# A change to a kernel

A Trainium2 kernel in raw Bass. Each change is traced through the code before it is run; then its result is given, and at the end why.

## The inputs

The reference program's inputs, by name, type and shape:

~~~text
x: float32 [16, 256, 128]
ctx_768: float32 [16, 64, 96]
mask_1x1xSxS2_bk0: bool [1, 1, 256, 64]
g_xattn: float32 [4]
g_ffn: float32 [4]
L0_xattn_Wq: float32 [128, 512]
L0_xattn_Wk: float32 [96, 512]
L0_xattn_Wv: float32 [96, 512]
L0_xattn_Wo: float32 [512, 128]
L0_xattn_bo: float32 [128]
L0_ffn_gate_w: float32 [8, 128]
L0_ffn_down_w: float32 [8, 64, 128]
L0_ffn_down_b: float32 [8, 64]
L0_ffn_up_w: float32 [8, 128, 64]
L0_ffn_up_b: float32 [8, 128]
L1_xattn_wq: float32 [128, 128]
L1_xattn_bq: float32 [128]
L1_xattn_wk: float32 [96, 128]
L1_xattn_bk: float32 [128]
L1_xattn_wv: float32 [96, 128]
L1_xattn_bv: float32 [128]
L1_xattn_wo: float32 [128, 128]
L1_xattn_bo: float32 [128]
L1_ffn_router_w: float32 [128, 8]
L1_ffn_router_b: float32 [8]
L1_ffn_we_gate: float32 [8, 128, 128]
L1_ffn_we_up: float32 [8, 128, 128]
L1_ffn_we_down: float32 [8, 128, 128]
L2_xattn_Wq: float32 [128, 1024]
L2_xattn_Wk: float32 [96, 1024]
L2_xattn_Wv: float32 [96, 1024]
L2_xattn_Wo: float32 [1024, 128]
L2_xattn_bo: float32 [128]
L2_ffn_gate_w: float32 [8, 128]
L2_ffn_gate_bias: float32 [8]
L2_ffn_w1: float32 [8, 128, 128]
L2_ffn_w3: float32 [8, 128, 128]
L2_ffn_w2: float32 [8, 128, 128]
L2_ffn_sw1: float32 [256, 128]
L2_ffn_sw3: float32 [256, 128]
L2_ffn_sw2: float32 [128, 256]
L3_xattn_ln_gamma: float32 [128]
L3_xattn_ln_beta: float32 [128]
L3_xattn_Wq: float32 [128, 1024]
L3_xattn_Wkv: float32 [96, 2048]
L3_xattn_Wo: float32 [1024, 128]
L3_xattn_bo: float32 [128]
L3_ffn_clip_x: float32 [1]
L3_ffn_clip_down: float32 [1]
L3_ffn_w_gate: float32 [352, 128]
L3_ffn_w_up: float32 [352, 128]
L3_ffn_w_down: float32 [128, 352]
~~~

## The kernel

This version passes the check below. Parts that the changes do not touch are left out, as marked.

~~~python
from contextlib import ExitStack
import concourse.bass as bass
from concourse import mybir
F32 = mybir.dt.float32
BF16 = mybir.dt.bfloat16
F32R = mybir.dt.float32r
U8 = mybir.dt.uint8
ALU = mybir.AluOpType
ACT = mybir.ActivationFunctionType
AX = mybir.AxisListType
ds = bass.ds
P = 128
BATCHES = 16
SEQ = 256
D = 128
KEYS = 64
DC = 96
TILES = BATCHES * SEQ // P
BANK = 512
# ... lines 20 to 25 left out
NEG = -1e30
BIG = 3e38
class Layer:
    def __init__(self, l, H, dh, K, before):
        self.l, self.H, self.dh, self.K, self.scale = l, H, dh, K, dh ** -0.5
        self.C = H // 2
        self.halves = H * KEYS // BANK
        self.wchunks = H * dh // P
        self.tile0 = TILES * l
        self.half0 = TILES * sum(b.halves for b in before)
        self.fill0 = BATCHES * sum(b.halves for b in before)
        self.small = dh < KEYS
        self.gfill0 = BATCHES * sum(b.halves for b in before if not b.small)
        self.prep0 = sum(b.wchunks for b in before)
        self.mn0 = sum(b.H // 8 for b in before)
ATTN = []
for _l, (_heads, _dh, _rows) in enumerate([(8, 64, DC), (16, 8, DC + 1), (16, 64, DC), (16, 64, DC)]):
    ATTN.append(Layer(_l, _heads, _dh, _rows, ATTN[:]))
FIRST, LAST = -5, 36
OPENING = (-5, -4, -3)
OPENING_EXPERT = {0: -5, 2: -4, 4: -3}
class Signals:
# ... lines 48 to 53 stand in the diff
        self.f0_loaded = sem("f0_loaded")
        self.f1_loaded = sem("f1_loaded")
        self.f2_loaded = sem("f2_loaded")
        self.f3_loaded = sem("f3_loaded")
        self.consts_made = sem("consts_made")
        self.consts2 = sem("consts2")
        self.tg_made = sem("tg_made")
        self.ctxT_done = sem("ctxT_done")
        self.ctxT_evac = sem("ctxT_evac")
        self.ctx_ones = sem("ctx_ones")
        self.wt_done = sem("wt_done")
        self.wt_evac = sem("wt_evac")
        self.mn_done = sem("mn_done")
        self.m_evac = sem("m_evac")
        self.n_evac = sem("n_evac")
        self.kvm_made = sem("kvm_made")
        self.kT_done = sem("kT_done")
        self.wq1_copied = sem("wq1_copied")
        self.q1_done = sem("q1_done")
        self.q1_evac = sem("q1_evac")
        self.kbd_made = sem("kbd_made")
        self.q_round = sem("q_round")
        self.bq_made = sem("bq_made")
        self.mask_made = sem("mask_made")
# ... lines 78 to 145 left out
        self.sig_exp = sem("sig_exp")
# ... lines 147 to 189 left out
def link(eng, sm, count):
    def step_done(ins):
        count[0] += 1
        ins.then_inc(sm, 1)
        eng.wait_ge(sm, count[0])
    return step_done
def flamingo_program(nc, io):
    with ExitStack() as ctx:
# ... lines 198 to 201 left out
        def sem(name):
            return ctx.enter_context(nc.semaphore(name))
        S = [ps("S0", [P, 1024]), ps("S1", [P, 1024])]
        PT = ps("PT", [P, 1024])
        GV = ps("GV", [P, BANK])
        OX = ps("OX", [P, BANK])
        halves = lambda t: (t[:, 0:BANK], t[:, BANK:2 * BANK])
        m_banks = [halves(PT), halves(S[0])]
        n_banks = [(GV[:, :], OX[:, :]), halves(S[1])]
# ... lines 211 to 221 left out
        ctx_in = arena[:, 8192:8192 + 8 * DC].rearrange("p (n d) -> p n d", n=8)
        wv_in = sb("wv_in", [P, 1024])
        wo_in = sb("wo_in", [P, 1024])
        hid3 = arena[:, :].rearrange("p (c t) -> p c t", c=3)
        wT = arena[:, 4096:4096 + 8 * 322].rearrange("p (c k) -> p c k", c=8)
        M = sb("M", [P, 16, D])
# ... lines 228 to 234 left out
        gates_in = sb("gates_in", [P, 8])
        tg = sb("tg", [P, 8])
        bo_in = sb("bo_in", [P, 4, D])
        add_row = sb("add_row", [P, D])
        ln_g = sb("ln_g", [P, 1])
        ln_b = sb("ln_b", [P, 1])
        bq_in = sb("bq_in", [P, 1])
        hmask = sb("hmask", [P, 16])
        bq_scaled = sb("bq_scaled", [P, 1])
        kvm = arena[:, 0:16 * (DC + 1)].rearrange("p (h k) -> p h k", h=16)
        kT = M[:, 0:8, :].rearrange("p h d -> p (h d)")
        wq1 = M[:, 8, :]
        qT = sb("qT", [P, 2, P])
        mask_in = sb("mask_in", [P, 2, KEYS], U8)
        mask_f = sb("mask_f", [P, 2, KEYS])
        mask_add = sb("mask_add", [P, 2, KEYS], BF16)
        mask_row = sb("mask_row", [P, 2])
# ... lines 252 to 268 left out
        gw_in = sb("gw_in", [8, 2, D])
# ... lines 270 to 273 left out
        router_b = sb("router_b", [P, 8])
        gbias = sb("gbias", [P, 8])
# ... lines 276 to 308 left out
        clip_in = sb("clip_in", [P, 2])
        sig = sb("sig", [P, 2])
# ... lines 311 to 327 left out
        stored = [s.out_stored0, s.out_stored1]
        ffn_tiles = {1: 8, 2: 10}
        k0 = {1: 0, 2: GROUPS * 8}
        x_tok = io["x"].rearrange("b (h p) d -> p (b h) d", p=P)
        out_tok = io["out"].rearrange("b (h p) d -> p (b h) d", p=P)
        block = ctx.enter_context(nc.Block())
        @block.sync
# ... lines 335 to 355 stand in the diff
                    sp.wait_ge(s.mn_done, a.mn0)
                if l == 2:
                    sp.wait_ge(s.wq1_copied, 1)
                w = a.H * a.dh
                nm = ["Wq", "Wk", "Wv", "Wo"] if l != 1 else ["wq", "wk", "wv", "wo"]
                sp.dma_start(wq_in[:, 0:w], io[f"L{l}_xattn_{nm[0]}"]).then_inc(s.attn_w_loaded, 16)
                if l == 3:
                    sp.dma_start(wk_in[0:DC, 0:w], io["L3_xattn_Wkv"][:, 0:w]).then_inc(s.attn_w_loaded, 16)
                    sp.dma_start(wv_in[0:DC, 0:w], io["L3_xattn_Wkv"][:, w:2 * w]).then_inc(s.attn_w_loaded, 16)
                else:
                    sp.dma_start(wk_in[0:DC, 0:w], io[f"L{l}_xattn_{nm[1]}"]).then_inc(s.attn_w_loaded, 16)
                    sp.dma_start(wv_in[0:DC, 0:w], io[f"L{l}_xattn_{nm[2]}"]).then_inc(s.attn_w_loaded, 16)
                sp.dma_start(wo_in[:, 0:w].rearrange("p (c n) -> p c n", n=D),
                             io[f"L{l}_xattn_{nm[3]}"].rearrange("(c p) n -> p c n", p=P)).then_inc(s.attn_w_loaded, 16)
# ... lines 370 to 378 stand in the diff
            load(upb_in[:, :], io["L0_ffn_up_b"], s.f0_loaded)
            load(db_in[:, :], io["L0_ffn_down_b"].rearrange("(j e) c -> j (e c)", e=2), s.f0_loaded)
            for n, w in enumerate(("we_gate", "we_up", "we_down")):
                load(moe1[:, n, :, :], io["L1_ffn_" + w].rearrange("e d f -> d e f"), s.f1_loaded)
            load(router_w[:, :], io["L1_ffn_router_w"], s.f1_loaded)
            for n, w in enumerate(("w1", "w3", "w2")):
                load(moe2_in[:, n, 0:8, :], io["L2_ffn_" + w].rearrange("e f d -> f e d"), s.f2_loaded)
            load(moe2_in[:, 0, 8:10, :], io["L2_ffn_sw1"].rearrange("(e f) d -> f e d", f=P), s.f2_loaded)
            load(moe2_in[:, 1, 8:10, :], io["L2_ffn_sw3"].rearrange("(e f) d -> f e d", f=P), s.f2_loaded)
            load(moe2_in[:, 2, 8:10, :], io["L2_ffn_sw2"].rearrange("d (e f) -> d e f", f=P), s.f2_loaded)
            for n, w in enumerate(("w_gate", "w_up")):
                load(q_in[:, n, 0:2, :], io["L3_ffn_" + w][0:256, :].rearrange("(c p) d -> p c d", p=P), s.f3_loaded)
                load(q_in[0:96, n, 2, :], io["L3_ffn_" + w][256:352, :], s.f3_loaded)
            load(q_in[:, 2, :, :].rearrange("p c i -> p (c i)")[:, 0:352], io["L3_ffn_w_down"], s.f3_loaded)
            for a in ATTN[1:]:
                attention_weights(a)
            for g in range(GROUPS):
                sp.wait_ge(s.y_done, g + 1)
                sp.dma_start(out_tok[:, 4 * g:4 * g + 4, :], x[:, 4 * g:4 * g + 4, :]).then_inc(stored[g % 2], 16)
            for n in range(2):
                sp.wait_ge(stored[n], 16 * (GROUPS // 2))
        W_LOADS = [64, 160, 224, 288]
        @block.gpsimd
        def _(pool):
# ... lines 403 to 421 left out
            def attention(a):
                steps_of_layer = sum(TILES * (1 if b.l != 3 else 6) for b in ATTN[:a.l])
                per = 6 if a.l == 3 else 1
                def step(t, r, i, between=None):
# ... lines 426 to 432 left out
                    if is_tile(n):
                        j = r
                        done(pool, s.mv_done, a.tile0 + n)
                        pool.tensor_tensor(rstd[:, j, 0:1], mv[:, j, 1:2], eps[:, :], ALU.add).then_inc(s.rstd_step, 1)
# ... lines 437 to 439 left out
                        else:
# ... lines 441 to 446 left out
                            pool.tensor_tensor(rstd[:, j, 3:4], rstd[:, j, 3:4], eps[:, :], ALU.add).then_inc(s.rstd_step, 1)
# ... lines 448 to 452 left out
                    if is_tile(n):
                        done(pool, s.mv2_done, a.tile0 + n)
                        pool.tensor_tensor(rstd2[:, q, 0:1], mv2[:, q, 1:2], eps[:, :], ALU.add).then_inc(s.rstd2_step, 1)
# ... lines 456 to 458 left out
                    if is_tile(n):
                        done(pool, s.zinv_done, a.tile0 + n)
                        pr = probs[:, (r + 1) % 4, 0:a.H * KEYS].rearrange("p (h k) -> p h k", h=a.H)
                        z = zinv[:, (r + 1) % 2, 0:a.H].unsqueeze(2).to_broadcast([P, a.H, KEYS])
# ... lines 463 to 479 left out
            def moe_splits(l):
                E, K0 = ffn_tiles[l], k0[l]
                pool.wait_ge(s.xnT_copied, TILES * l)
                for g in range(2):
                    split_tokens(l, g, slice(g, g + 1))
# ... lines 485 to 489 left out
            step = attention(ATTN[0])
# ... lines 491 to 501 left out
            for g in range(2):
                split_tokens(0, g, slice(g, g + 1))
            pool.wait_ge(s.g_done, ATTN[1].gfill0)
# ... lines 505 to 511 left out
            pool.wait_ge(s.m_evac, ATTN[2].mn0)
            pool.wait_ge(s.mn_done, ATTN[2].mn0)
            step = attention(ATTN[1])
# ... lines 515 to 517 left out
            qround = link(pool, s.q_round, [0])
            pool.wait_ge(s.q_step, Q3["inverses"])
            for n in range(9):
                m = n if n < 6 else 6
                w = q_in[:, n // 3, n % 3, :]
                qround(pool.tensor_scalar(w, w, q_inv[:, m:m + 1], MAGIC, ALU.mult, ALU.add))
            qa = q_in[:, :, :, :].rearrange("p a c d -> p (a c d)")
            qround(pool.tensor_scalar(qa, qa, -MAGIC, QMAX, ALU.add, ALU.min))
            qround(pool.tensor_scalar(qa, qa, -QMAX - 1.0, None, ALU.max))
            step = attention(ATTN[2])
# ... lines 528 to 530 left out
            step = attention(ATTN[3])
# ... lines 532 to 542 left out
            def add_y(g, r):
                done(pool, s.y_mul, g)
                pool.tensor_tensor(x[:, ds(4 * g, 4), :], y[:, r, :, :], x[:, ds(4 * g, 4), :], ALU.add).then_inc(s.y_done, 1)
            for r in range(2):
                add_y(r, r)
            with pool.Fori(1, 4) as i:
                for r in range(2):
# ... lines 550 to 561 stand in the diff
                    n = a.prep0 + c
                    act.wait_ge(s.wt_done, n + 1)
                    act.activation(wT[:, c, 0:P + 2 * K], wT_bank(c)[:, 0:P + 2 * K], ACT.Copy).then_inc(s.wt_evac, 1)
                if between:
                    between()
                if a.small:
                    for q in range(2):
                        act.wait_ge(s.kT_done, q + 1)
                        act.activation(kT[:, BANK * q:BANK * q + BANK], S[0][:, BANK * q:BANK * q + BANK], ACT.Copy).then_inc(s.m_evac, 1)
                for q in range(a.H // 8):
                    act.wait_ge(s.mn_done, a.mn0 + q + 1)
                    for out, banks, sm, func, scale in ((M, m_banks[q], s.m_evac, ACT.Copy, a.scale),
                                                        (N, n_banks[q], s.n_evac, ACT.Identity, tg[0:K, a.l:a.l + 1])):
                        if out is M and a.small:
                            continue
                        by_parity = out[0:K, 8 * q:8 * q + 8, :].rearrange("p (c e) d -> p e c d", e=2)
                        for e in range(2):
                            ins = act.activation(by_parity[:, e, :, :], banks[e][0:K, :].rearrange("p (c d) -> p c d", d=D), func, scale=scale)
                        ins.then_inc(sm, 1)
            def attention(a):
                routed, rt0 = a.l in (1, 2), TILES * (a.l - 1)
                def step(t, r, i, between=None):
                    n = t + 1
                    if is_tile(n):
                        done(act, s.sub_done, a.tile0 + n)
                        pr = probs[:, (r + 1) % 4, 0:a.H * KEYS]
                        act.activation(pr, pr, ACT.Exp).then_inc(s.exp_done, 1)
                    n = t + 3
                    if is_tile(n):
# ... lines 591 to 595 left out
                        if a.l == 3:
                            act.activation(dst, OX[:, 0:P], ACT.Identity, scale=ln_g[:, :], bias=ln_b[:, :]).then_inc(s.xT_evac, 1)
# ... lines 598 to 608 left out
                    def filled(k):
                        if r % 2 == 1:
                            pair, kk = i + (r + 5) // 4, k + (a.halves if r == 1 else 0)
                            if a.small or not is_pair(pair):
# ... lines 613 to 635 left out
                    if a.small and is_tile(t + 3):
                        done(act, s.q1_done, t + 3)
                        done(act, s.scores_done, a.tile0 + t + 1)
                        act.activation(qT[:, (r + 3) % 2, :], GV[:, 0:P], ACT.Identity, scale=a.scale, bias=bq_scaled[:, :]).then_inc(s.q1_evac, 1)
                    if between:
                        between()
                    filled(a.halves - 1)
                    if routed and is_tile(t - 3):
# ... lines 644 to 650 stand in the diff
            for q in range(2):
                act.wait_ge(s.w0_done, q + 1)
                dst = w_high[:, UP0:UP0 + BANK] if q == 0 else w0[:, 4:8, :].rearrange("p j n -> p (j n)")
                act.activation(dst, S[0][:, BANK * q:BANK * q + BANK], ACT.Copy).then_inc(s.w0_evac, 1)
            act.wait_ge(s.gwT_done, 1)
            act.activation(gw_db[:, :], GV[:, 0:20], ACT.Copy).then_inc(s.gwT_evac, 1)
            act.wait_ge(s.f0_logits, 1)
            act.activation(lg[0:16, 0, :], OX[0:16, 0:8], ACT.Copy, scale=1.0 / SEQ).then_inc(s.f0_lg, 1)
            act.wait_ge(s.route_step, ROUTE["exp0_ready"])
            act.activation(ra[0:16, 0, :], lg[0:16, 1, :], ACT.Exp).then_inc(s.f0_exp, 1)
            prep(ATTN[1])
# ... lines 662 to 697 left out
            step1 = attention(ATTN[1])
            opening(step1)
            steps(act, step1)
            def second_exp():
                act.wait_ge(s.route_step, ROUTE["exp1_ready"])
                act.activation(r2[:, :], r1[:, :], ACT.Exp).then_inc(s.route_exp, 1)
            prep(ATTN[2], second_exp)
            step2 = attention(ATTN[2])
# ... lines 706 to 713 left out
            act.activation(ra[:, :, :], lg[:, :, :], ACT.Exp).then_inc(s.route_exp, 1)
            prep(ATTN[3])
            step3 = attention(ATTN[3])
# ... lines 717 to 724 left out
            def gate3(g):
                act.activation(xnT[:, ds(g * BANK, BANK)], xnT[:, ds(g * BANK, BANK)], ACT.Identity,
                               scale=sx[:, 1:2], bias=magic[:, :]).then_inc(s.x_scaled, 1)
# ... lines 728 to 734 left out
            def silu_of(g, c):
# ... lines 736 to 738 left out
                act.activation(silu3[:, c, :], src, ACT.Silu, scale=gscale[:, c:c + 1]).then_inc(s.silu3_done, 1)
# ... lines 740 to 756 left out
            def scale_h2(g):
                hv = hid3[:, 2, g * BANK:(g + 1) * BANK]
                act.activation(hv, hv, ACT.Identity, scale=sx[:, 3:4], bias=magic[:, :]).then_inc(s.h2_scaled, 1)
# ... lines 760 to 763 left out
                act.activation(hq[:, g % 2, :, :], hid3[:, :, g * BANK:(g + 1) * BANK], ACT.Identity, bias=neg_magic[:, :]).then_inc(s.hq_made, 1)
            act.wait_ge(s.q3_step, Q3["h_scale"])
            scale_h2(0)
            for g in range(GROUPS):
                if g + 1 < GROUPS:
                    scale_h2(g + 1)
                integers_h(g)
# ... lines 771 to 784 stand in the diff
                dve.tensor_scalar(add_row[:, :], bo_in[:, a.l, :], tg[:, a.l:a.l + 1], 1.0 / a.H, ALU.mult, ALU.mult).then_inc(s.add_row_made, 1)
                dve.wait_ge(s.add_row_made, 2 * a.l + 1)
                row = N[DC:DC + 1, 0:a.H, :]
                bias = add_row[DC:DC + 1, :].unsqueeze(1).to_broadcast([1, a.H, D])
                if a.small:
                    dve.wait_ge(s.n_evac, a.mn0 + a.H // 8)
                    dve.tensor_tensor(row, row, bias, ALU.add).then_inc(s.add_row_made, 1)
                else:
                    dve.tensor_copy(row, bias).then_inc(s.add_row_made, 1)
            def attention(a):
                H = a.H
                W = H * KEYS
                def tokens(n):
                    return x[:, ds(n, 1), :].rearrange("p a d -> p (a d)")
                def step(t, r, i, between=None):
                    if is_tile(t - 1):
                        T, xt = a.tile0 + t - 1, tokens(t - 1)
                        dve.wait_ge(s.out_done, T + 1)
                        if a.l == 3:
                            dve.scalar_tensor_tensor(out=xt, in0=OX[:, 2 * P:3 * P], scalar=mask_row[:, (r + 1) % 2:(r + 1) % 2 + 1], in1=xt,
                                                     op0=ALU.add, op1=ALU.add).then_inc(s.x_done, 1)
                        else:
                            dve.tensor_tensor(xt, OX[:, 2 * P:3 * P], xt, ALU.add).then_inc(s.x_done, 1)
# ... lines 808 to 817 left out
                    if a.l == 3 and is_tile(t - 3):
                        dve.wait_ge(s.xn2_done, a.tile0 + t - 2)
                        dve.tensor_reduce(amax_x[:, ds(t - 3, 1)], xn2[:, (r + 1) % 2, :], AX.X, ALU.max,
# ... lines 821 to 828 left out
                    if is_tile(n):
                        T, p, j = a.tile0 + n, r % 2, (r + 2) % 4
                        sc = S[p][:, 0:W].rearrange("p (h k) -> p h k", h=H)
                        dve.wait_ge(s.scores_done, T + 1)
                        dve.tensor_reduce(nmax[:, p, 0:H], sc, AX.X, ALU.max, negate=True).then_inc(s.max_done, 1)
# ... lines 834 to 837 left out
                    if is_tile(n):
                        dve.wait_ge(s.max_done, T + 1)
                        done(dve, s.turned, a.half0 + a.halves * (n - 4) + a.halves - 1)
                        dve.tensor_tensor(probs[:, j, 0:W].rearrange("p (h k) -> p h k", h=H), sc,
                                          nmax[:, p, 0:H].unsqueeze(2).to_broadcast([P, H, KEYS]), ALU.add).then_inc(s.sub_done, 1)
                    n = t + 1
                    if is_tile(n):
                        T, p, j = a.tile0 + n, (r + 1) % 2, (r + 1) % 4
                        dve.wait_ge(s.exp_done, T + 1)
                        dve.tensor_reduce(zsum[:, p, 0:H], probs[:, j, 0:W].rearrange("p (h k) -> p h k", h=H), AX.X,
                                          ALU.add).then_inc(s.sum_done, 1)
                        dve.wait_ge(s.sum_done, T + 1)
                        done(dve, s.probs_done, T - 2)
                        dve.reciprocal(zinv[:, p, 0:H], zsum[:, p, 0:H]).then_inc(s.zinv_done, 1)
# ... lines 852 to 862 left out
            route = link(dve, s.route_step, route_count)
            def top2(n, p, L, A, B, one, two, v1, v2, t1):
                bc = lambda v: v.unsqueeze(2).to_broadcast([p, n, 8])
                rv = rev[0:p, :].unsqueeze(1).to_broadcast([p, n, 8])
                route(dve.tensor_reduce(v1, L, AX.X, ALU.max))
                route(dve.tensor_tensor(A, L, bc(v1), ALU.is_equal))
                route(dve.tensor_tensor(A, A, rv, ALU.mult))
                route(dve.tensor_reduce(t1, A, AX.X, ALU.max))
                route(dve.tensor_tensor(one, A, bc(t1), ALU.is_equal))
                route(dve.scalar_tensor_tensor(out=B, in0=one, scalar=-BIG, in1=L, op0=ALU.mult, op1=ALU.add))
                route(dve.tensor_reduce(v2, B, AX.X, ALU.max))
                route(dve.tensor_tensor(A, B, bc(v2), ALU.is_equal))
                route(dve.tensor_tensor(A, A, rv, ALU.mult))
                route(dve.tensor_reduce(t1, A, AX.X, ALU.max))
# ... lines 877 to 886 stand in the diff
            at("pooled")
            dve.wait_ge(s.w0_evac, 1)
            dve.tensor_tensor(w_low[:, UP0:UP0 + BANK], S[0][:, 0:BANK], w_high[:, UP0:UP0 + BANK].bitcast(F32),
                              ALU.subtract).then_inc(s.w0_low, 1)
            dve.wait_ge(s.f0_lg, 1)
            L, E0, G0, Z0 = lg[0:16, 0:1, :], lg[0:16, 1:2, :], ra[0:16, 0:1, :], lg[0:16, 2:3, :]
            u = lambda v: v[0:16, 0:1]
            bc0 = lambda v: u(v).unsqueeze(2).to_broadcast([16, 1, 8])
            route(dve.tensor_reduce(u(m1), L, AX.X, ALU.max))
            route(dve.tensor_tensor(E0, L, bc0(m1), ALU.subtract))
            at("exp0_ready")
            a1 = ATTN[1]
            dve.tensor_scalar(bq_scaled[:, :], bq_in[:, :], a1.scale, None, ALU.mult).then_inc(s.bq_made, 1)
            dve.wait_ge(s.wt_evac, a1.prep0 + 1)
            dve.tensor_tensor(kvm[:, :, :], wT[:, 0, P + a1.K:P + 2 * a1.K].unsqueeze(1).to_broadcast([P, 16, a1.K]),
                              hmask[:, :].unsqueeze(2).to_broadcast([P, 16, a1.K]), ALU.mult).then_inc(s.kvm_made, 1)
            dve.wait_ge(s.f0_exp, 1)
            route(dve.tensor_reduce(u(r1), G0, AX.X, ALU.add))
# ... lines 905 to 907 left out
            route(dve.tensor_tensor(u(r1), u(m1), u(m2), ALU.add))
            route(dve.tensor_scalar(u(r1), u(r1), 1e-8, None, ALU.add))
            route(dve.reciprocal(u(r2), u(r1)))
            route(dve.tensor_tensor(oh1[0:16, 0:1, :], oh1[0:16, 0:1, :], oh2[0:16, 0:1, :], ALU.add))
            route(dve.tensor_tensor(Z0, Z0, oh1[0:16, 0:1, :], ALU.mult))
            route(dve.tensor_scalar(Z0, Z0, u(r2), tg[0:16, 4:5], ALU.mult, ALU.mult))
# ... lines 914 to 926 left out
            def add0(g, r):
                done(dve, s.down0_done, g)
                xg = x[:, ds(4 * g, 4), :].rearrange("p t d -> p (t d)")
                dve.tensor_tensor(xg, PT[:, BANK * r:BANK * r + BANK], xg, ALU.add).then_inc(s.x0_done, 1)
# ... lines 931 to 933 left out
            prep(ATTN[1])
            dve.wait_ge(s.f3_loaded, 80)
            dve.wait_ge(s.sig_exp, 1)
            q = link(dve, s.q_step, [0])
            q(dve.tensor_reduce(q_max[:, 0:6], q_in[:, 0:2, :, :].rearrange("p a c d -> p (a c) d"), AX.X, ALU.max, apply_absolute_value=True))
            q(dve.tensor_reduce(q_max[:, 6:7], q_in[:, 2, :, :].rearrange("p c d -> p (c d)"), AX.X, ALU.max, apply_absolute_value=True))
# ... lines 940 to 943 left out
            q(dve.tensor_scalar(row_d[:, :], ident[:, :], q_max[:, 6:7], tg[:, 7:8], ALU.mult, ALU.mult))
            q(dve.tensor_scalar(sig[:, :], sig[:, :], 1.0, None, ALU.add))
            q(dve.reciprocal(sig[:, :], sig[:, :]))
            q(dve.tensor_scalar(sig[:, :], sig[:, :], 1.0 / QMAX, None, ALU.mult))
# ... lines 948 to 952 left out
            step1 = attention(ATTN[1])
# ... lines 954 to 959 left out
            def moe(l, step):
# ... lines 961 to 966 left out
                def gather(k, g, e):
                    done(dve, s.down_done, k)
                    done(dve, s.acc_done, k - 1)
                    for q in range(4):
                        xt = x[:, ds(4 * g + q, 1), :].rearrange("p a d -> p (a d)")
                        ins = dve.scalar_tensor_tensor(
                            out=xt, in0=PT[:, BANK * (e % 2) + P * q:BANK * (e % 2) + P * q + P],
                            scalar=gate[:, ds(4 * g + q, 1), e:e + 1].rearrange("p a b -> p (a b)"), in1=xt,
                            op0=ALU.mult, op1=ALU.add)
# ... lines 976 to 997 left out
            route(dve.tensor_tensor(lg[:, :, :], lg[:, :, :],
                                    router_b[:, :].unsqueeze(1).to_broadcast([P, TILES, 8]), ALU.add))
# ... lines 1000 to 1003 left out
            route(dve.tensor_scalar(r1[:, :], r2[:, :], 1.0, None, ALU.add))
# ... lines 1005 to 1008 left out
            route(dve.tensor_tensor(ra[:, :, :], ra[:, :, :], rb[:, :, :], ALU.add))
            route(dve.tensor_scalar(gate[:, :, 0:8], ra[:, :, :], tg[:, 5:6], None, ALU.mult))
            prep(ATTN[2])
            step2 = attention(ATTN[2])
# ... lines 1013 to 1015 left out
            route(dve.tensor_reduce(m1[:, :], lg[:, :, :], AX.X, ALU.max))
# ... lines 1017 to 1023 left out
            route(dve.tensor_reduce(r1[:, :], ra[:, :, :], AX.X, ALU.add))
            route(dve.reciprocal(r2[:, :], r1[:, :]))
            route(dve.tensor_tensor(gate[:, :, 0:8], ra[:, :, :], bct(r2[:, :]), ALU.mult))
            route(dve.tensor_tensor(lg[:, :, :], gate[:, :, 0:8], gbias[:, :].unsqueeze(1).to_broadcast([P, TILES, 8]), ALU.add))
            top2(TILES, P, lg[:, :, :], ra[:, :, :], rb[:, :, :], oh1[:, :, :], oh2[:, :, :], m1[:, :], m2[:, :], r1[:, :])
            route(dve.tensor_tensor(oh1[:, :, :], oh1[:, :, :], oh2[:, :, :], ALU.add))
            route(dve.tensor_tensor(oh2[:, :, :], gate[:, :, 0:8], oh1[:, :, :], ALU.mult))
            route(dve.tensor_scalar(gate[:, :, 0:8], oh2[:, :, :], tg[:, 6:7], None, ALU.mult))
            route(dve.tensor_copy(gate[:, :, 8:10], tg[:, 6:7].unsqueeze(1).to_broadcast([P, TILES, 2])))
            prep(ATTN[3])
            step3 = attention(ATTN[3])
            moe(2, step3)
            steps(dve, step3)
            q3 = link(dve, s.q3_step, [0])
            dve.wait_ge(s.xT2_evac, 4 * TILES)
            dve.wait_ge(s.amax_x_done, TILES)
            dve.tensor_reduce(amax1[:, 0:1], amax_x[:, :], AX.X, ALU.max).then_inc(s.amax_done, 1)
            dve.wait_ge(s.gmax_done, 1)
            q3(dve.tensor_tensor(sx[:, 0:1], gmax[:, 0:1], sig[:, 0:1], ALU.mult))
# ... lines 1043 to 1054 left out
            def maximum(g):
                done(dve, s.h3_done, 3 * g + 2)
                dve.tensor_reduce(amax[:, ds(g, 1)], hid3[:, :, ds(g * BANK, BANK)], AX.XY, ALU.max, apply_absolute_value=True).then_inc(s.q3_step, 1)
# ... lines 1058 to 1068 left out
            dve.tensor_reduce(amax1[:, 1:2], amax[:, 0:GROUPS], AX.X, ALU.max).then_inc(s.amax_done, 1)
            dve.wait_ge(s.gmax_done, 2)
            q3 = link(dve, s.q3_step, [3 + GROUPS])
            q3(dve.tensor_tensor(sx[:, 2:3], gmax[:, 1:2], sig[:, 1:2], ALU.mult))
# ... lines 1073 to 1076 left out
            def scale_h(g):
                hv = hid3[:, 0:2, g * BANK:(g + 1) * BANK]
                dve.tensor_scalar(hv, hv, sx[:, 3:4], MAGIC, ALU.mult, ALU.add).then_inc(s.h_scaled, 1)
# ... lines 1080 to 1098 left out
        def _(pe):
            def mm(out, lhsT, rhs, start=True, stop=True):
                return pe.matmul(out, lhsT, rhs, start=start, stop=stop)
            pe.wait_ge(s.consts2, 4)
            pe.wait_ge(s.ctx_loaded, 16)
            for n in range(8):
                ins = pe.transpose(S[0][0:DC, P * n:P * n + P], ctx_in[:, n, :], ident[:, :])
                if n % 4 == 3:
                    ins.then_inc(s.ctxT_done, 1)
            def prep(a):
                K = a.K
                pe.wait_ge(s.attn_w_loaded, W_LOADS[a.l])
                if a.l == 0:
                    pe.wait_ge(s.ctxT_evac, 2)
                for c in range(a.wchunks):
                    if c >= 4:
                        pe.wait_ge(s.wt_evac, a.prep0 + c - 3)
                    if c == 2 and a.l == 3:
                        pe.wait_ge(s.w2_evac, 8)
                        pe.wait_ge(s.w2_low, 5)
                    o = wT_bank(c)
                    pe.transpose(o[:, 0:P], wq_in[:, c * P:c * P + P], ident[:, :])
                    pe.transpose(o[:, P:P + K], wk_in[0:K, c * P:c * P + P], ident[0:K, 0:K])
                    pe.transpose(o[:, P + K:P + 2 * K], wv_in[0:K, c * P:c * P + P], ident[0:K, 0:K]).then_inc(s.wt_done, 1)
                pe.wait_ge(s.wt_evac, a.prep0 + min(a.wchunks, 4))
                if a.small:
                    for q in range(2):
                        mm(S[0][:, BANK * q:BANK * q + BANK], wk_in[0:K, 0:P], ctxT[0:K, BANK * q:BANK * q + BANK]).then_inc(s.kT_done, 1)
                    pe.wait_ge(s.kvm_made, 1)
                for h in range(a.H):
                    q, cols = h // 8, slice(P * (h // 2 % 4), P * (h // 2 % 4) + P)
                    if h == 8:
                        pe.wait_ge(s.wt_evac, a.prep0 + a.wchunks)
                    if a.small:
                        ins = mm(n_banks[q][h % 2][0:K, cols], kvm[:, h, :], wo_in[:, 0:P])
                    else:
                        c, p0 = h // 2, 64 * (h % 2)
                        rows = slice(p0, p0 + 64)
                        mm(m_banks[q][h % 2][0:K, cols], wT[rows, c, P:P + K], wT[rows, c, 0:P])
                        ins = mm(n_banks[q][h % 2][0:K, cols], wT[rows, c, P + K:P + 2 * K], wo_in[rows, c * P:c * P + P])
                    if h % 8 == 7:
                        ins.then_inc(s.mn_done, 1)
                pe.wait_ge(s.m_evac, a.mn0 + a.H // 8)
                pe.wait_ge(s.n_evac, a.mn0 + a.H // 8)
            def attention(a):
                H, K = a.H, a.K
                routed, rt0 = a.l in (1, 2), TILES * (a.l - 1)
                def step(t, r, i, between=None):
                    n = t + 2
                    if is_tile(n):
                        T, p = a.tile0 + n, r % 2
                        gb = 2 * i + (r + 2) // 2
                        pe.wait_ge(s.xT_evac, T + 1)
                        done(pe, s.sub_done, T - 2)
                        if a.small:
# ... lines 1154 to 1159 left out
                        for k in range(a.halves):
                            o = S[p][:, BANK * k:BANK * k + BANK]
                            cols = slice(BANK * k, BANK * k + BANK)
                            if a.small:
                                ins = mm(o, qT[:, p, :], G[:, ((r + 2) // 2) % 2, cols])
                            else:
                                ins = mm(o, xT[:, p, :], G[:, gs, cols].rearrange("p a c -> p (a c)"), stop=a.l != 3)
                            if a.l == 3:
                                ins = mm(o.rearrange("p (h k) -> p h k", h=8), ident_bf[:, :],
                                         mask_add[:, p, :].unsqueeze(1).to_broadcast([P, 8, KEYS]), start=False)
# ... lines 1170 to 1180 left out
                    if routed and is_tile(t - 4):
# ... lines 1182 to 1184 left out
                        mm(OX[:, 3 * P:3 * P + 8], xn2T[:, r % 2, :], router_w[:, :] if a.l == 1 else gwT[:, 1, :]).then_inc(s.router_done, 1)
# ... lines 1186 to 1191 left out
                    def fill(k):
                        if r % 2 == 1:
                            pair, kk = i + (r + 5) // 4, k + (a.halves if r == 1 else 0)
                            if a.small or not is_pair(pair):
# ... lines 1196 to 1204 left out
                            for h in range(4):
                                ins = mm(GV[:, P * h:P * h + P], M[0:K, 4 * kk + h, :], ctxT[0:K, ds(pair * P, P)])
                            ins.then_inc(s.g_done, 1)
                        else:
# ... lines 1209 to 1212 left out
                            if k == 0:
                                pe.wait_ge(s.ctx_b_done, BATCHES * a.l + b + 1)
                                m = b + 1 if not isinstance(b, int) else min(b + 1, BATCHES - 1)
                                if a.small:
# ... lines 1217 to 1219 left out
                            else:
                                done(pe, s.v_evac, a.fill0 + a.halves * b + k - 1)
                                if a.small:
                                    pe.wait_ge(s.q1_evac, t + 4)
                            rhs = N[0:DC + 1, 8 * k:8 * k + 8, :].rearrange("p (c e) d -> p e c d", e=2)
                            for e in range(2):
                                ins = mm(GV[64 * e:64 * e + 64, :].rearrange("p (c d) -> p c d", d=D), ctx_b[0:DC + 1, par, :], rhs[:, e, :, :])
# ... lines 1227 to 1236 left out
                    def output():
# ... lines 1238 to 1245 left out
                        for c in range(a.C):
                            if c % 4 == 0:
                                done(pe, s.turned_evac, a.half0 + a.halves * t + c // 4)
                            ins = mm(OX[:, 2 * P:3 * P], pT[:, r % 2, P * c:P * c + P], V[:, (r // 2) % 2, P * c:P * c + P],
# ... lines 1250 to 1255 left out
                    if a.small and is_tile(t + 3):
# ... lines 1257 to 1261 left out
                        mm(GV[:, 0:P], wq1, xT[:, (r + 3) % 2, :]).then_inc(s.q1_done, 1)
                    if between:
                        between()
                    if not a.small:
                        fill(a.halves - 1)
                    if is_tile(t):
                        output()
# ... lines 1269 to 1280 stand in the diff
            for q in range(2):
                for j in range(4):
                    src = down_in[:, j, :] if q == 0 else up_in[:, j, :]
                    ins = pe.transpose(S[0][:, BANK * q + P * j:BANK * q + P * j + P], src, ident[:, :])
                ins.then_inc(s.w0_done, 1)
            for n in range(2):
                ins = pe.transpose(GV[:, 8 * n:8 * n + 8], gw_in[:, n, :], ident[0:8, 0:8])
# ... lines 1288 to 1290 left out
            mm(OX[0:16, 0:8], pooled[:, :], gwT[:, 0, :]).then_inc(s.f0_logits, 1)
# ... lines 1292 to 1294 left out
            prep(ATTN[1])
# ... lines 1296 to 1299 left out
            for j in range(4):
                ins = mm(GV[:, 16 * j:16 * j + 16], sel_e[:, j, :], w0T[:, :])
            ins.then_inc(s.f0_cols, 1)
            def up0(g, r):
                pe.wait_ge(s.x_split, 2 * g + 2)
                for j in range(4):
                    done(pe, s.act0_done, 4 * (g - 1) + j)
                    o = S[j // 2][:, BANK * (j % 2):BANK * (j % 2) + BANK]
                    cols = slice(UP0 + P * j, UP0 + P * j + P)
                    mm(o, w_low[:, cols], xh[:, r, :], stop=False)
                    mm(o, w_high[:, cols], xl[:, r, :], start=False, stop=False)
                    mm(o, w_high[:, cols], xh[:, r, :], start=False).then_inc(s.up0_done, 1)
            def down0(g, r):
                done(pe, s.gated0_done, 4 * g + 3)
                done(pe, s.x0_done, g - 2)
                for q in range(4):
                    o = PT[:, BANK * r + P * q:BANK * r + P * q + P]
                    for j in range(4):
                        mm(o, h0[:, r, j, P * q:P * q + P], w0[:, 4 + j, :], start=(j == 0), stop=False)
                    ins = mm(o, ones[0:8, :], w0bias[:, ds(2 * g + q // 2, 1), :].rearrange("p a d -> p (a d)"), start=False)
# ... lines 1320 to 1335 left out
            step1 = attention(ATTN[1])
            opening(step1)
            pe.wait_ge(s.x0_done, GROUPS)
            def moe(l, step, down_w):
                E, K0 = ffn_tiles[l], k0[l]
                def gate_up(k, g, e):
                    if e == 0:
                        pe.wait_ge(s.x_split, 2 * GROUPS * l + 2 * g + 2)
                    par = slice(g % 2, g % 2 + 1) if isinstance(g, int) else ds(g % 2, 1)
                    high, low = (v[:, par, :].rearrange("p a t -> p (a t)") for v in (xh, xl))
                    for n, sm in enumerate((s.silu_done, s.hid_done)):
                        done(pe, sm, k - 2)
                        cols = slice(P * (E * n + e), P * (E * n + e) + P)
                        o = S[n][:, BANK * (e % 2):BANK * (e % 2) + BANK]
                        mm(o, w_low[:, cols], high, stop=False)
                        mm(o, w_high[:, cols], low, start=False, stop=False)
                        ins = mm(o, w_high[:, cols], high, start=False)
                    ins.then_inc(s.gu_done, 1)
                def down(k, e):
                    done(pe, s.hid_done, k)
                    done(pe, s.acc_done, k - 2)
                    for q in range(4):
                        o = BANK * (e % 2) + P * q
                        ins = mm(PT[:, o:o + P], hid[:, e % 2, P * q:P * q + P], down_w[:, e, :])
# ... lines 1360 to 1383 left out
            prep(ATTN[2])
            step2 = attention(ATTN[2])
# ... lines 1386 to 1399 left out
            prep(ATTN[3])
            step3 = attention(ATTN[3])
# ... lines 1402 to 1413 left out
            mm(GV[:, 0:D], ones[:, :], row_d[:, :]).then_inc(s.q3_rs, 1)
            pe.wait_ge(s.q_evac, 4)
            def gate_up3(g):
                done(pe, s.xq_made, g)
                rhs = xq[:, ds(g, 1), :].rearrange("p a t -> p (a t)")
                for c in range(3):
                    done(pe, s.silu3_done, 3 * (g - 1) + c)
                    mm(S[0][:, BANK * c:BANK * c + BANK] if c < 2 else PT[:, 0:BANK], wq3[:, 0, c, :], rhs)
                    done(pe, s.h3_done, 3 * (g - 1) + c)
                    mm(S[1][:, BANK * c:BANK * c + BANK] if c < 2 else PT[:, BANK:2 * BANK], wq3[:, 1, c, :], rhs).then_inc(s.gu3_done, 1)
# ... lines 1424 to 1426 left out
            def down3(g, r):
# ... lines 1428 to 1430 left out
                for q in range(4):
                    for c in range(3):
                        ins = mm(PT[:, BANK * r + P * q:BANK * r + P * q + P], hq[:, r, c, P * q:P * q + P], wq3[:, 2, c, :],
                                 start=(c == 0), stop=(c == 2))
                ins.then_inc(s.down3_done, 1)
            pe.wait_ge(s.h3_done, 3 * GROUPS)
            down3(0, 0)
            down3(1, 1)
# ... lines 1439 to 1445 stand in the diff
        "L0_xattn_Wq", "L0_xattn_Wk", "L0_xattn_Wv", "L0_xattn_Wo", "L0_xattn_bo",
        "L0_ffn_gate_w", "L0_ffn_down_w", "L0_ffn_down_b", "L0_ffn_up_w", "L0_ffn_up_b",
        "L1_xattn_wq", "L1_xattn_bq", "L1_xattn_wk", "L1_xattn_bk", "L1_xattn_wv", "L1_xattn_bv",
        "L1_xattn_wo", "L1_xattn_bo",
        "L1_ffn_router_w", "L1_ffn_router_b", "L1_ffn_we_gate", "L1_ffn_we_up", "L1_ffn_we_down",
        "L2_xattn_Wq", "L2_xattn_Wk", "L2_xattn_Wv", "L2_xattn_Wo", "L2_xattn_bo",
        "L2_ffn_gate_w", "L2_ffn_gate_bias", "L2_ffn_w1", "L2_ffn_w3", "L2_ffn_w2", "L2_ffn_sw1", "L2_ffn_sw3",
        "L2_ffn_sw2",
        "L3_xattn_ln_gamma", "L3_xattn_ln_beta", "L3_xattn_Wq", "L3_xattn_Wkv", "L3_xattn_Wo", "L3_xattn_bo",
        "L3_ffn_clip_x", "L3_ffn_clip_down", "L3_ffn_w_gate", "L3_ffn_w_up", "L3_ffn_w_down"]
def kernel(**inputs):
# ... lines 1457 to 1460 left out
    arrays, io = {}, {}
    for name in _INS:
        a = np.ascontiguousarray(inputs[name])
        arrays[f"in_{name}"] = a
        io[name] = nc.dram_tensor(f"in_{name}", a.shape, mybir.dt.from_np(a.dtype), kind="ExternalInput").ap()
    io["out"] = nc.dram_tensor("out", (BATCHES, SEQ, D), F32, kind="ExternalOutput").ap()
# ... lines 1467 to 1469 left out
~~~

## The check

Each version is built for the chip and then run in the instruction-level simulator with its race detector on. The run must end, and the outputs must be finite and agree with the reference within bounds. A version can fail by a data race, a semaphore race, a deadlock, NaN or inf, wrong values, a read of memory that it has not written, or a refusal by the build. The simulator fills memory that was never written with NaN and refuses most reads of bytes that still belong to an earlier tile.

## Change 1, to the kernel above

~~~diff
--- before.py
+++ after.py
@@ -48,6 +48,8 @@
     def __init__(self, sem):
         self.x_loaded = sem("x_loaded")
         self.small_loaded = sem("small_loaded")
+        self.gates_loaded = sem("gates_loaded")
+        self.x0_loaded = sem("x0_loaded")
         self.mask_loaded = sem("mask_loaded")
         self.ctx_loaded = sem("ctx_loaded")
         self.attn_w_loaded = sem("attn_w_loaded")
@@ -335,21 +337,6 @@
         def _(sp):
             def load(dst, src, sm):
                 sp.dma_start(dst, src).then_inc(sm, 16)
-            sp.dma_start(ctx_in[:, :, :], io["ctx_768"].rearrange("b k d -> (b k) d").rearrange("(n p) d -> p n d", p=P)).then_inc(s.ctx_loaded, 16)
-            load(gates_in[:, 0:4], io["g_xattn"].partition_broadcast(P), s.small_loaded)
-            load(gates_in[:, 4:8], io["g_ffn"].partition_broadcast(P), s.small_loaded)
-            for l in range(4):
-                load(bo_in[:, l, :], io[f"L{l}_xattn_bo"].partition_broadcast(P), s.small_loaded)
-            load(ln_g[:, :], io["L3_xattn_ln_gamma"].rearrange("(p a) -> p a", a=1), s.small_loaded)
-            load(ln_b[:, :], io["L3_xattn_ln_beta"].rearrange("(p a) -> p a", a=1), s.small_loaded)
-            load(bq_in[:, :], io["L1_xattn_bq"].rearrange("(p a) -> p a", a=1), s.small_loaded)
-            load(router_b[:, :], io["L1_ffn_router_b"].partition_broadcast(P), s.small_loaded)
-            load(gbias[:, :], io["L2_ffn_gate_bias"].partition_broadcast(P), s.small_loaded)
-            load(clip_in[:, 0:1], io["L3_ffn_clip_x"].partition_broadcast(P), s.small_loaded)
-            load(clip_in[:, 1:2], io["L3_ffn_clip_down"].partition_broadcast(P), s.small_loaded)
-            load(gw_in[:, 0, :], io["L0_ffn_gate_w"], s.small_loaded)
-            load(gw_in[:, 1, :], io["L2_ffn_gate_w"], s.small_loaded)
-            load(mask_in[:, :, :], io["mask_1x1xSxS2_bk0"].rearrange("a b (h p) k -> p (a b h) k", p=P), s.small_loaded)
             def attention_weights(a):
                 l = a.l
                 if l:
@@ -370,9 +357,25 @@
                 if l == 1:
                     sp.dma_start(wk_in[DC:DC + 1, 0:P], io["L1_xattn_bk"].rearrange("(a n) -> a n", a=1)).then_inc(s.attn_w_loaded, 16)
                     sp.dma_start(wv_in[DC:DC + 1, 0:P], io["L1_xattn_bv"].rearrange("(a n) -> a n", a=1)).then_inc(s.attn_w_loaded, 16)
+            sp.dma_start(ctx_in[:, :, :], io["ctx_768"].rearrange("b k d -> (b k) d").rearrange("(n p) d -> p n d", p=P)).then_inc(s.ctx_loaded, 16)
             attention_weights(ATTN[0])
+            load(gates_in[:, 0:4], io["g_xattn"].partition_broadcast(P), s.gates_loaded)
+            load(gates_in[:, 4:8], io["g_ffn"].partition_broadcast(P), s.gates_loaded)
+            load(clip_in[:, 0:1], io["L3_ffn_clip_x"].partition_broadcast(P), s.gates_loaded)
+            load(clip_in[:, 1:2], io["L3_ffn_clip_down"].partition_broadcast(P), s.gates_loaded)
+            load(bo_in[:, 0, :], io["L0_xattn_bo"].partition_broadcast(P), s.gates_loaded)
             for q in range(4):
-                sp.dma_start(x[:, 8 * q:8 * q + 8, :], x_tok[:, 8 * q:8 * q + 8, :]).then_inc(s.x_loaded, 16)
+                load(x[:, 8 * q:8 * q + 8, :], x_tok[:, 8 * q:8 * q + 8, :], s.x_loaded if q else s.x0_loaded)
+            for l in range(1, 4):
+                load(bo_in[:, l, :], io[f"L{l}_xattn_bo"].partition_broadcast(P), s.small_loaded)
+            load(ln_g[:, :], io["L3_xattn_ln_gamma"].rearrange("(p a) -> p a", a=1), s.small_loaded)
+            load(ln_b[:, :], io["L3_xattn_ln_beta"].rearrange("(p a) -> p a", a=1), s.small_loaded)
+            load(bq_in[:, :], io["L1_xattn_bq"].rearrange("(p a) -> p a", a=1), s.small_loaded)
+            load(router_b[:, :], io["L1_ffn_router_b"].partition_broadcast(P), s.small_loaded)
+            load(gbias[:, :], io["L2_ffn_gate_bias"].partition_broadcast(P), s.small_loaded)
+            load(gw_in[:, 0, :], io["L0_ffn_gate_w"], s.small_loaded)
+            load(gw_in[:, 1, :], io["L2_ffn_gate_w"], s.small_loaded)
+            load(mask_in[:, :, :], io["mask_1x1xSxS2_bk0"].rearrange("a b (h p) k -> p (a b h) k", p=P), s.small_loaded)
             sp.wait_ge(s.consts2, 4)
             load(down_in[:, :, :], io["L0_ffn_down_w"].rearrange("(j e) c d -> (e c) j d", e=2), s.f0_loaded)
             load(up_in[:, :, :].rearrange("p j (e c) -> p (j e) c", e=2), io["L0_ffn_up_w"].rearrange("e d c -> d e c"), s.f0_loaded)
@@ -550,12 +553,13 @@
                     add_y(2 * i + r, r)
         @block.scalar
         def _(act):
-            act.wait_ge(s.small_loaded, SMALL)
-            act.activation(tg[:, :], gates_in[:, :], ACT.Tanh).then_inc(s.tg_made, 1)
-            act.activation(sig[:, :], clip_in[:, :], ACT.Exp, scale=-1.0).then_inc(s.sig_exp, 1)
             for q in range(2):
                 act.wait_ge(s.ctxT_done, q + 1)
                 act.activation(ctxT[0:DC, BANK * q:BANK * q + BANK], S[0][0:DC, BANK * q:BANK * q + BANK], ACT.Copy).then_inc(s.ctxT_evac, 1)
+            def gates():
+                act.wait_ge(s.gates_loaded, GATES)
+                act.activation(tg[:, :], gates_in[:, :], ACT.Tanh).then_inc(s.tg_made, 1)
+                act.activation(sig[:, :], clip_in[:, :], ACT.Exp, scale=-1.0).then_inc(s.sig_exp, 1)
             def prep(a, between=None):
                 K = a.K
                 for c in range(a.wchunks):
@@ -644,7 +648,7 @@
                         act.wait_ge(s.xT2_evac, a.tile0 + t - 2)
                         act.activation(xnT[:, ds((t - 3) * P, P)], xn2T[:, (r + 1) % 2, :], ACT.Copy).then_inc(s.xnT_copied, 1)
                 return step
-            prep(ATTN[0])
+            prep(ATTN[0], gates)
             step = attention(ATTN[0])
             opening(step)
             steps(act, step)
@@ -771,14 +775,6 @@
         @block.vector
         def _(dve):
             dve.memset(ctxT[DC:P, :], 1.0).then_inc(s.ctx_ones, 1)
-            dve.wait_ge(s.small_loaded, SMALL)
-            dve.wait_ge(s.tg_made, 1)
-            mstep = link(dve, s.mask_made, [0])
-            mstep(dve.tensor_copy(mask_f[:, :, :], mask_in[:, :, :]))
-            mstep(dve.tensor_reduce(mask_row[:, :], mask_f[:, :, :], AX.X, ALU.max))
-            mstep(dve.tensor_scalar(mask_add[:, :, :], mask_f[:, :, :], -1.0, -NEG, ALU.add, ALU.mult))
-            mstep(dve.tensor_scalar(mask_row[:, :], mask_row[:, :], -1.0, BIG, ALU.add, ALU.mult))
-            mstep(dve.tensor_scalar(mask_row[:, :], mask_row[:, :], BIG, 0.0, ALU.mult, ALU.mult))
             def prep(a):
                 if a.l:
                     dve.wait_ge(s.add_row_made, 2 * a.l)
@@ -877,10 +873,20 @@
                 route(dve.tensor_tensor(two, A, bc(t1), ALU.is_equal))
             def at(name):
                 assert ROUTE[name] == route_count[0], (name, route_count[0])
-            dve.wait_ge(s.x_loaded, 64)
+            dve.wait_ge(s.gates_loaded, GATES)
+            dve.wait_ge(s.tg_made, 1)
             prep(ATTN[0])
             step = attention(ATTN[0])
+            dve.wait_ge(s.x0_loaded, 16)
             opening(step)
+            dve.wait_ge(s.small_loaded, SMALL)
+            mstep = link(dve, s.mask_made, [0])
+            mstep(dve.tensor_copy(mask_f[:, :, :], mask_in[:, :, :]))
+            mstep(dve.tensor_reduce(mask_row[:, :], mask_f[:, :, :], AX.X, ALU.max))
+            mstep(dve.tensor_scalar(mask_add[:, :, :], mask_f[:, :, :], -1.0, -NEG, ALU.add, ALU.mult))
+            mstep(dve.tensor_scalar(mask_row[:, :], mask_row[:, :], -1.0, BIG, ALU.add, ALU.mult))
+            mstep(dve.tensor_scalar(mask_row[:, :], mask_row[:, :], BIG, 0.0, ALU.mult, ALU.mult))
+            dve.wait_ge(s.x_loaded, 48)
             steps(dve, step)
             dve.wait_ge(s.xT2_evac, TILES)
             route(dve.tensor_reduce(pooled[:, :], token_sum[:, :].rearrange("p (b t) -> p b t", b=BATCHES), AX.X, ALU.add))
@@ -1269,12 +1275,12 @@
                     if a.small:
                         fill(1)
                 return step
-            pe.wait_ge(s.mask_made, 5)
             prep(ATTN[0])
             pe.wait_ge(s.add_row_made, 2)
             step = attention(ATTN[0])
             opening(step)
             steps(pe, step)
+            pe.wait_ge(s.mask_made, 5)
             pe.wait_ge(s.xT2_evac, TILES)
             pe.wait_ge(s.f0_loaded, 64)
             pe.wait_ge(s.small_loaded, SMALL)
@@ -1439,7 +1445,8 @@
             with pe.Fori(1, 4) as i:
                 for r in range(2):
                     down3(2 * i + r, r)
-SMALL = 16 * 16
+GATES = 5 * 16
+SMALL = 11 * 16
 ROUTE = {"pooled": 1, "exp0_ready": 3, "gates0": 23, "exp1_ready": 36, "exp2_ready": 45}
 Q3 = {"inverses": 6, "weights": 10, "x_scale": 3, "h_scale": 3 + GROUPS + 2}
 _INS = ["x", "ctx_768", "mask_1x1xSxS2_bk0", "g_xattn", "g_ffn",
~~~

### Trace

1. The diff, in order.
 - Signals: new semaphores `gates_loaded` and `x0_loaded`.
 - SP: the constant loads move. Gates, clips and the layer 0 bias signal `gates_loaded`; x quarter 0 signals `x0_loaded`; the rest signal `x_loaded` or `small_loaded`.
 - ACT: the `small_loaded` wait goes. The Tanh into `tg` and the Exp into `sig` move into `gates()`.
 - ACT: `prep(ATTN[0], gates)` calls it as `between`.
 - DVE: the waits on `small_loaded` and `tg_made`, and the five mask instructions, leave the top.
 - DVE: new waits on `gates_loaded` and `tg_made` precede prep. `x0_loaded` is waited before the opening. The mask work and `x_loaded >= 48` follow the opening.
 - PE: the wait for `mask_made >= 5` moves from before `prep(ATTN[0])` to after `steps(pe, step)`.
 - Constants: `GATES = 80`, `SMALL = 176`.

2. Do the load counts match? `gates_loaded` has two gate loads, two clip loads and one bo load: 5 x 16 = 80. `small_loaded` has three bo loads, ln_g, ln_b, bq_in, router_b, gbias, two gw loads and the mask: 3 + 5 + 2 + 1 = 11, giving 176. `x_loaded` takes q = 1, 2, 3, which is 48, and `x0_loaded` takes 16. Each wait asks for the full total, so no intermediate DMA count can satisfy one. The counts close exactly.

3. Can the opening read an x tile from a later quarter? `OPENING` is (-5, -4, -3). The printed stages reach t + 3, which is 0 at t = -3; the statistics stage on DVE lies in lines left out. With `FIRST = -5`, a lead of five tiles would touch tiles 0, 1 and 2. Quarter 0 holds tiles 0 to 7, and `dve.wait_ge(s.x0_loaded, 16)` stands before `opening(step)`. Steady steps follow `x_loaded >= 48`. Nothing printed reads past tile 7 early.

4. Is there a new deadlock? SP issues every x and small load before `sp.wait_ge(s.consts2, 4)`, and `attention_weights(ATTN[0])` skips its `if l` waits. DVE waiting on `small_loaded` after the opening therefore depends only on DMAs. ACT reaches `gates()` after four `wt_done` counts, which PE supplies after the contexts and weights. Layer 0 has wchunks = 8 * 64 / 128 = 4, so PE needs no `wt_evac` inside its chunk loop and then waits for 4, which ACT gives before `gates()`. DVE waits for `tg_made`, which ACT then supplies. No cycle appears.

5. Do later consumers still have their inputs? `bq_in`, `router_b` and `gbias` are read on DVE after its `small_loaded` wait. PE still has its own `small_loaded` wait before `gw_in`. ACT reads `ln_g` and `ln_b` in layer 3, far after DVE results that follow the small wait have passed to ACT through `sub_done`. `mask_add` is read by PE in layer 3, after its moved `mask_made >= 5`. DVE's `add_row` reads `bo_in[:, 0, :]` and `tg` after `gates_loaded >= 80` and `tg_made >= 1`. These orderings hold.

6. What orders ACT's own read of `tg` after its write? The write is `act.activation(tg[:, :], gates_in[:, :], ACT.Tanh).then_inc(s.tg_made, 1)`. The read, for q = 0 in `prep(ATTN[0])`, is the Identity activation with `scale=tg[0:K, a.l:a.l + 1]`, a pointer operand. ACT has no wait on `tg_made` in this printed function.

7. Before the change the path was indirect. Tanh raised `tg_made`; DVE waited on it and then raised `mask_made` to 5. PE waited for that before `prep(ATTN[0])`, its matmuls raised `mn_done`, and ACT waited `mn_done >= 1` before reading `tg`. The semaphore chain closed the ACT-to-ACT dependency.

8. Can any part of that chain survive? The new order on ACT is: evacuate wT chunks 0 to 3, raising `wt_evac` to 4; then Tanh; then Exp of `sig`; then wait `mn_done >= 1`; then two M activations; then the first N activation. PE's path to `mn_done = 1` needs `consts2`, `ctx_loaded`, `attn_w_loaded`, `ctxT_evac >= 2` and `wt_evac >= 4`. All ACT increments in that list come from instructions before Tanh. The heads h = 0 to 7 then run with no further wait, and h = 7 raises `mn_done`. None of this implies completion of Tanh. DVE's `tg_made` wait does not feed PE until `add_row_made >= 2`, which PE awaits after prep.

9. Does ACT's queue order supply the missing ordering? The Trainium skill's VectorE page says that a semaphore-less same-engine read of a fresh per-partition operand can be stale, and names a ScalarE accumulator output used as the next op's scale too. It also says that one intervening DVE op removed staleness in its measurement. Here Exp and two M activations intervene, so stale values on silicon are unlikely. That is a timing observation, however, and FIFO issue is not a completion wait. The kernel's own form treats such pairs as needing waits: ACT waits for its own `xT2_evac` before copying `xn2T`, and DVE waits for its own `add_row_made` and `max_done`. A race detector working from semaphore order has no edge here.

10. Does the M evacuation create that edge by accident? Its activations raise `m_evac` only for q = 0 and are not awaited by ACT before N. For layer 0, H // 8 = 1, so there is no second trip that could carry one either. The pair of `tg` accesses stays unordered on every schedule.

11. Are there other effects on PSUM? PE's transposes into S[0] and ACT's reads keep their `ctxT_done`, `ctxT_evac`, `wt_done` and `wt_evac` waits. M and N banks for q = 0 are PT, GV and OX, and DVE touches none of them until `out_done` or `scores_done`. The N bias row is partition 96 while ACT writes partitions 0 to 95, so they are disjoint.

12. Weighing: load totals, x staging and progress close. The first unmet ordering is the Tanh write of `tg` against the Identity activation's scale read in `prep(ATTN[0])`, caused by moving both the Tanh and PE's `mask_made` wait. The values would probably be right, so the expected report is a race on SBUF `tg`. The residual chance of passing rests on a detector that accepts ACT program order across intervening instructions.

Verdict before the run: it fails with a data race (chance of passing: 12 in 100).

### Result

The version failed with a data race.

~~~text
RaceCondition: Single-core race (core 0)
READ(tg) without proper synchronization with prior op WRITE(tg) which is Activation instruction #7, but this READ is only synchronized with Activation instructions through #6.
Prior Instruction I-1554 : ACT Activation wait:S[gates_loaded]>=80 out=[dt.float32@tg_set:[[8, 128], [1, 8]]] in=[dt.float32@gates_in_set:[[8, 128], [1, 8]], 0, 1, 0] func=ActivationFunctionType.Tanh  update:S[tg_made]++1
Current Instruction I-1559 : ACT Activation out=[dt.float32@N_set:[[2048, 96], [256, 4], [1, 128]]] in=[dt.float32@GV_set:[[512, 96], [1, 512]], 0, dt.float32@tg_set:[[8, 96], [1, 1]], 0] func=ActivationFunctionType.Identity 
~~~

## Trying a fix

Step 8 found this fault: I-1554 is the Tanh write of `tg`, Activation instruction #7; I-1559 is the `N` Identity, whose `scale` reads `tg` while synchronized only through #6. ACT needs its own `tg_made` wait, and `gates()` precedes every such read.

~~~diff
--- before.py
+++ after.py
@@ -561,4 +561,5 @@
                 act.activation(tg[:, :], gates_in[:, :], ACT.Tanh).then_inc(s.tg_made, 1)
                 act.activation(sig[:, :], clip_in[:, :], ACT.Exp, scale=-1.0).then_inc(s.sig_exp, 1)
+                act.wait_ge(s.tg_made, 1)
             def prep(a, between=None):
                 K = a.K
~~~

The Tanh raises `tg_made` on completion, and ACT now waits for that before the evacuations of M and N, in layer 0 and later. The wait cannot deadlock, since the Tanh precedes it on the same queue and needs only `gates_loaded >= 80`. No count changes. The remaining risk is a second ordering that the old early waits on `mask_made` or `small_loaded` supplied to a line left out; the printed consumers show none. Chance of passing: 88 in 100.

The patched version passed the check.

The run confirms that the wait orders the `tg` pair and that no other fault shows in this check; the patched version was not run on a chip. The patch cures the fault and keeps the new load staging. The M evacuations, which do not read `tg`, now also follow the Tanh's completion. A wait just before the N activation would spare them, but no run tested that place.

## Why change 1 failed

The rule, from the message, is that ACT's program order does not count as synchronization: a later read on the same queue needs a semaphore path that covers the write's completion, or an explicit drain. Before the change, `tg_made` passed through DVE to `mask_made`, and PE waited for `mask_made >= 5` before `prep(ATTN[0])`, so `mn_done` carried the Tanh's completion to ACT.

The Trainium skill's VectorE page reports stale reads of a ScalarE accumulator output by the next op, but also that one intervening DVE op removed staleness. Here Exp and two M activations intervene, so harm on a chip is unclear (not run).

The trace in hindsight. The trace's forecast of a data race was right. Steps 6 to 8 decided it and hold: the same-engine pair, the former path through `mask_made`, and PE's remaining waits, which end before the Tanh. Step 3's "lead of five tiles" is a guess over left-out lines, and step 9 takes `xT2_evac` for ACT's own semaphore although its increment is not printed. Step 12's doubt whether the detector accepts intervening instructions is settled: it does not. The patched version keeps every `gates_loaded` and `x0_loaded` wait and the later place of the mask work, so the load staging of the change passes the check.

To carry over. When a cross-engine wait is moved later, list the pairs of accesses that it ordered indirectly, pairs on one engine included, and recount which instructions the remaining semaphore chain proves complete, operands passed as `scale` included.
